# A change to a kernel

A Trainium2 kernel in raw Bass. Each change is traced through the code before it is run; then its result is given, and at the end why.

## The kernel

This version passes the check below. Parts that the changes do not touch are left out, as marked.

~~~python
from contextlib import ExitStack
import numpy as np
import concourse.bass as bass
from concourse import mybir
F32 = mybir.dt.float32
F32R = mybir.dt.float32r
BF16 = mybir.dt.bfloat16
I32 = mybir.dt.int32
U32 = mybir.dt.uint32
ALU = mybir.AluOpType
ACT = mybir.ActivationFunctionType
AX = mybir.AxisListType
MAGIC = 1.5 * 2.0**23
LN_EPS = 1e-5
XATTN_EPS = 1e-6
QUANT_FLOOR = 1e-5
PATCH_CLIP = 65536.0
def need(eng, sem, count):
    if isinstance(count, int) and count <= 0:
        return
    eng.wait_ge(sem, count)
def chain(eng, sem, count):
    done = [0]
    def link(ins, wait=need):
        done[0] += 1
        ins.then_inc(sem, 1)
        wait(eng, sem, count + done[0])
    return link
def build(nc, a, out):
    B, S, D = a["x"].shape
    J, C = a["ctx_2048"].shape[1:]
    INNER = a["L0_xattn_Wq"].shape[1]
    DH = a["L0_xattn_null_kv"].shape[1]
    H = INNER // DH
    F = a["L0_ffn_w1"].shape[0]
    E = a["L1_ffn_Wg"].shape[1]
    FF = a["L1_ffn_W1"].shape[2]
    assert S == 128 and D == 128 and C == 256 and DH == 64 and B % 4 == 0
    GB = 4
    NG = B // GB
    QH = H // 4
    JN = J + 1
    CC = C // 128
    FC = F // 128
    FFC = FF // 128
    SCALE = DH**-0.5
    CAP = B * S + 128
    TILES = 2 * B * S // 128 + E
    POWERS = 12
    CT_LAST = 4 * (NG - 2) + 3 + 8 + 1
    logp = np.float32(-0.001)
    dt = np.float32(-np.log(-np.expm1(logp)))
# ... lines 53 to 55 left out
    with ctx:
        def sb(name, shape, dtype=F32):
            return ctx.enter_context(nc.sbuf_tensor(name, shape, dtype))
        def sem(name):
            return ctx.enter_context(nc.semaphore(name))
        x_res = sb("x_res", [128, B, D])
        G = sb("G", [128, 2, GB, H, JN])
# ... lines 63 to 74 left out
        before = sb("before", [128, 128], BF16)
        ones_bf = sb("ones_bf", [128, 128], BF16)
        ident = sb("ident", [128, 128])
# ... lines 78 to 96 left out
        expert_no = sb("expert_no", [128, E])
        gp = sb("gp", [128, 5, B])
# ... lines 99 to 106 left out
        V = sb("V", [JN, 2, H, DH + 1])
# ... lines 108 to 124 left out
        hp = sb("hp", [J, D])
        dep = sb("dep", [J, D])
        pick = sb("pick", [J, S])
        xs = sb("xs", [128, 2, D])
        xsT = sb("xsT", [128, S])
        raw1, raw2, raw3, raw4, rawy = (sb(f"raw_{n}", [128, 6]) for n in ("x", "x2", "x3", "x4", "y"))
        mv1, mv2, mv3, mv4, mvy = (sb(f"mv_{n}", [128, 2]) for n in ("x", "x2", "x3", "x4", "y"))
        var1, var2, var3, var4, vary = (sb(f"var_{n}", [128, 1]) for n in ("x", "x2", "x3", "x4", "y"))
        r1, r2, r3, r4, ry = (sb(f"rstd_{n}", [128, 1]) for n in ("x", "x2", "x3", "x4", "y"))
# ... lines 134 to 146 left out
        first_row = sb("first_row", [128, E])
        row_of = sb("row_of", [128, E])
        row_pick = sb("row_pick", [128, 2, E])
        row_now = sb("row_now", [128, 2, 2], U32)
        row_all = sb("row_all", [128, B, 2])
        row_idx = sb("row_idx", [128, 2, GB * 2], U32)
        pad_row = sb("pad_row", [1, E], I32)
        tile_no = sb("tile_no", [1, TILES])
        tile_at = sb("tile_at", [1, 2, TILES], I32)
        n_rows = sb("n_rows", [128, 6, E])
        best_all = sb("best_all", [128, B, 2])
        at_all = sb("at_all", [128, B, 2])
        flat = G[:, :, :, :, :].rearrange("p a b h j -> p (a b h j)")
        taken = [0]
        def part(n):
            taken[0] += n
            assert taken[0] <= 2 * GB * H * JN
            return flat[:, taken[0] - n:taken[0]]
# ... lines 165 to 181 left out
        tile_f = ffn[0:1, :, :].rearrange("p a n -> p (a n)")[:, 2 * TILES * E:2 * TILES * E + 6 * TILES].rearrange("p (i t) -> p i t", i=6)
# ... lines 183 to 190 left out
        zero_row = sb("zero_row", [128, 128])
        plug = sb("plug", [B, S], BF16)
        with ExitStack() as first:
            def weights(name, shape):
                return first.enter_context(nc.sbuf_tensor(name, shape, F32R))
            A_hi = weights("A_hi", [128, CC, H, D])
            A_lo = weights("A_lo", [128, CC, H, D])
            wv_hi = weights("wv_hi", [128, CC, INNER])
        eb1 = sb("eb1", [128, E, FF])
        xt = sb("xt", [128, 4, D])
        xtT = sb("xtT", [128, 2, 128])
        hb = sb("hb", [128, 2, FF])
        hbT = sb("hbT", [128, 2, FFC, 128])
        ye = sb("ye", [128, 4, D])
        yg = sb("yg", [128, 2, GB, 2, D])
        move = yg[:, 0, :, :, :].rearrange("p b k d -> p (b k d)")[:, 0:2 * B * E].rearrange("p (r e) -> p r e", e=E)
        move_by = sb("move_by", [128, 2 * B])
        bank = [ctx.enter_context(nc.psum_tensor(f"bank{i}", [128, 512], F32)) for i in range(8)]
        SC, PT, AV, YH, GC, VO, T1, T2 = bank
        edge_d = nc.dram_tensor("edge_d", (B, S), F32, kind="Internal").ap()
        xe_d = nc.dram_tensor("xe_d", (E * CAP + 128, D), F32, kind="Internal").ap()
        ye_d = nc.dram_tensor("ye_d", (128 * TILES, D), F32, kind="Internal").ap()
        plug_d = nc.dram_tensor("plug_d", (B, S), BF16, kind="Internal").ap()
        ld_names = ["wq", "wk", "x0", "x1", "wv", "wout", "len", "small", "row", "edge", "plug_st", "plug", "moe"]
        ld = {n: sem(f"loaded_{n}") for n in ld_names}
# ... lines 216 to 220 left out
        prep_pool = sem("prep_pool")
# ... lines 222 to 231 left out
        names = """s_done pT_done av_done oT_done G_done V_done xT_done conv_done qT_done w2_done hT_done
# ... lines 233 to 237 left out
            c_soft c_norm c_y c_st c_h2 c_conv c_gate c_pool1 c_pool2 c_pool3 c_pool4 c_pooly c_poolc
            g_exp stored c_moe moe_sum mask_ready pos_done pos_taken row_ready so_far_ready c_row
            scattered0 scattered1 n_done rows_known tiles_known padded xt_in0 xt_in1 xt_in2 xt_in3 xT_out xT_in
            h_out hb_in hbT_out hbT_in y_out ye_in ye_st0 ye_st1 ye_st2 ye_st3 idx_ready got0 got1""".split()
        m = {n: sem(n) for n in names}
        raw_sem = [sem(f"raw_{n}") for n in ("y", "x", "x2", "x3", "x4", "c")]
        def valid(b, n=B):
            return not isinstance(b, int) or 0 <= b < n
        def apart(eng, sem, count):
            if isinstance(count, int) and count <= 0:
                return
            if not isinstance(count, int):
                at = counts[eng.engine]
                eng.reg_mov(at, count)
                count = at
            eng.wait_ge(main_ready, 1)
            eng.wait_ge(sem, count)
        def upto(n, last):
            return min(n, last) if isinstance(n, int) else n
        def back(b, q, k, d):
            return b + (q - d) // 4, (q - d) % 4, (k + (q - d) // 4) % 4
        def program(eng, slot):
            def group(g):
                for j in range(16):
                    slot(g, j // 4, j % 4, 4 * g + j // 4, 16 * g + j)
            for g in (-2, -1, 0, 1):
                group(g)
            with eng.Fori(2, NG - 1) as g:
                group(g)
            for g in (NG - 1, NG):
                group(g)
        counts = {e.engine: e.alloc_register(f"count_{i}") for i, e in enumerate((nc.vector, nc.gpsimd))}
        block = ctx.enter_context(nc.Block())
        SMALL = 17
        LEN_LOADS = 4
        NULL_LOADS = 4
        @block.sync
        def _(sp):
# ... lines 276 to 297 left out
            def slot(g, k, q, b, s):
                if q == 0:
                    if not isinstance(b, int) or 0 <= b + 9 < CT_LAST:
                        need(sp, m["cT_done"], b + 8)
                        sp.dma_start(rows[:, (k + 1) % 2, :], a["ctx_2048"][(b + 9) % B]).then_inc(ld_rows[(k + 1) % 2], 16)
                    if valid(b - 1):
                        need(sp, m["hp_ready"], b - 2)
                        sp.dma_start(patch[:, (k + 1) % 2, :], a["ctx_2048"][b - 1]).then_inc(ld_patch[(k + 1) % 2], 16)
# ... lines 306 to 311 left out
            sp.dma_start(b2r, a["L1_ffn_b2"].partition_broadcast(128)).then_inc(ld["moe"], 16)
            sp.wait_ge(m["G_done"], 16 * NG)
            sp.dma_start(eb1[:, :, :], a["L1_ffn_b1"].partition_broadcast(128)).then_inc(ld["moe"], 16)
            for i in range(2):
                sp.wait_ge(m[f"scattered{i}"], 16 * B)
            sp.dma_start(xe_d[E * CAP:E * CAP + 128, :], zero_row[:, :]).then_inc(m["padded"], 16)
            sp.wait_ge(m["rows_known"], 1)
            for e in range(E):
                at = sp.value_load(pad_row[0:1, e:e + 1], min_val=0, max_val=E * CAP - 128)
                sp.dma_start(xe_d[bass.ds(at, 128), :], zero_row[:, :]).then_inc(m["padded"], 16)
            sp.wait_ge(m["tiles_known"], 1)
            sp.wait_ge(m["padded"], 16 * (E + 1))
            def load_tile(u, j):
                at = sp.value_load(tile_at[0:1, 0, bass.ds(4 * u + j, 1)], min_val=0, max_val=E * CAP)
                sp.dma_start(xt[:, j, :], xe_d[bass.ds(at, 128), :]).then_inc(m[f"xt_in{j}"], 16)
            for j in range(4):
                load_tile(0, j)
            with sp.Fori(1, TILES // 4) as u:
                for j in range(4):
                    sp.wait_ge(m["xT_out"], 4 * u - 3 + j)
                    load_tile(u, j)
            out_v = out.rearrange("(t b) s d -> t s b d", b=GB)
            with sp.Fori(0, NG) as t:
                sp.wait_ge(m["moe_sum"], 2 * GB * (t + 1))
                sp.dma_start(out_v[t], x_res[:, bass.ds(GB * t, GB), :]).then_inc(m["stored"], 16)
            sp.wait_ge(m["stored"], 16 * NG)
        @block.gpsimd
        def _(pool):
            pool.memset(nullk[:, :], 0.0).then_inc(prep_pool, 1)
            pool.memset(V[:, :, :, :], 1.0).then_inc(prep_pool, 1)
            pool.memset(ident[:, :], 0.0).then_inc(prep_pool, 1)
            pool.memset(ones[:, :], 1.0).then_inc(prep_pool, 1)
            pool.memset(half[:, :], -0.5).then_inc(prep_pool, 1)
            pool.memset(xqT_hi[:, :].bitcast(F32), 0.0).then_inc(prep_pool, 1)
            pool.memset(xqT_lo[:, :].bitcast(F32), 0.0).then_inc(prep_pool, 1)
            pool.memset(scanT[:, :], 0.0).then_inc(prep_pool, 1)
            pool.memset(zero_row[:, :], 0.0).then_inc(prep_pool, 1)
            pool.wait_ge(prep_pool, 9)
            step = chain(pool, prep_pool, 9)
            step(pool.affine_select(out=ident[:, :], in_=ident[:, :], compare_op=ALU.not_equal, fill=1.0, base=0,
# ... lines 352 to 367 left out
            step(pool.affine_select(out=before[:, :], in_=ones_bf[:, :], compare_op=ALU.is_ge, fill=0.0, base=-1,
                                    pattern=[[1, 128]], channel_multiplier=-1))
            step(pool.iota(first_row[:, :], pattern=[[CAP, E]], base=0, channel_multiplier=0,
                           allow_small_or_imprecise_dtypes=True))
            step(pool.iota(tile_no[:, :], pattern=[[1, TILES]], base=0, channel_multiplier=0,
                           allow_small_or_imprecise_dtypes=True))
            def rstd(b, var, root, ready, sem_c, src, eps, stat):
                apart(pool, stat, b + 1)
                step = chain(pool, sem_c, b)
                step(pool.tensor_scalar(var[:, :], src, eps, None, ALU.add))
                pool.tensor_tensor(root[:, :], var[:, :], half[0:root.shape[0], :], ALU.pow).then_inc(ready, 1)
            def slot(g, k, q, b, s):
# ... lines 380 to 417 left out
                        step(pool.tensor_tensor(var3[:, :], ratio3[:, 2:3], half[:, :], ALU.pow))
                        pool.tensor_tensor(r3[:, :], var3[:, :], ratio3[:, 0:1], ALU.mult).then_inc(m["rs3"], 1)
                if q == 3 and valid(b - 4):
                    apart(pool, m["row_ready"], b - 3)
                    for i in range(2):
                        pool.indirect_dma_start(xe_d, bass.IndirectOffsetOnAxis(ap=row_now[:, k % 2, i:i + 1], axis=0),
                                                xs[:, k % 2, :], None).then_inc(m[f"scattered{k % 2}"], 16)
                if q == 3 and valid(b - 2):
                    apart(pool, m["z_ready"], b - 1)
                    need(pool, m["qT_done"], b - 2)
                    pool.tensor_scalar(q3[:, :], z3, -MAGIC, None, ALU.add).then_inc(m["q_ready"], 1)
            pool.wait_ge(ld["x0"], 16)
            pool.wait_ge(ld["x1"], 16)
            pool.wait_ge(shift_ready, 1)
            program(pool, slot)
            with pool.Fori(0, TILES // 4) as u:
                for j in range(4):
                    pool.wait_ge(m["ye_in"], 4 * u + j + 1)
                    pool.dma_start(ye_d.rearrange("(t r) d -> t r d", r=128)[4 * u + j], ye[:, j, :])\
                        .then_inc(m[f"ye_st{j}"], 16)
            for j in range(4):
                pool.wait_ge(m[f"ye_st{j}"], 16 * (TILES // 4))
            with pool.Fori(0, NG // 2) as u:
                for i in range(2):
                    apart(pool, m["idx_ready"], 2 * u + i + 1)
                    for jb in range(GB):
                        for kk in range(2):
                            pool.indirect_dma_start(yg[:, i, jb, kk, :], None, ye_d,
                                                    bass.IndirectOffsetOnAxis(ap=row_idx[:, i, 2 * jb + kk:2 * jb + kk + 1], axis=0))\
                                .then_inc(m[f"got{i}"], 16)
        JOBS = 21
        A_JOBS = range(6, 14)
        TAP_JOBS = range(17, 20)
        def a_job(n):
            r = (n - 6) % 4
            return (n - 6) // 4, 8 * (r // 2) + r % 2
        def low_parts(n):
            return sum(j in A_JOBS or j in TAP_JOBS for j in range(n))
        @block.tensor
        def _(pe):
            for n in range(JOBS):
# ... lines 459 to 461 left out
                if n < 2:
                    if n == 0:
                        pe.wait_ge(prep_pool, 17)
                        pe.wait_ge(ld["wq"], 16)
                    for i in range(4):
# ... lines 467 to 503 left out
            pe.wait_ge(ld["wout"], 16)
            pe.wait_ge(prep_split, 2)
            pe.wait_ge(main_ready, 1)
            pe.wait_ge(prep_pool, 17 + POWERS + 5)
            def split3(o, w_hi, w_lo, x_hi, x_lo, first, last):
                pe.matmul(o, w_lo, x_hi, start=first, stop=False)
                pe.matmul(o, w_hi, x_lo, start=False, stop=False)
                return pe.matmul(o, w_hi, x_hi, start=False, stop=last)
            def slot(g, k, q, b, s):
                if q == 3 and valid(b - 4):
# ... lines 514 to 516 left out
                    pe.matmul(AV[:, 264:264 + E], before[:, :], mask[:, :], start=True, stop=False)
                    pe.matmul(AV[:, 264:264 + E], ones_bf[:, :], so_far[:, :], start=False, stop=True).then_inc(m["pos_done"], 1)
                if valid(s - 2, 4 * B):
                    t = s - 2
# ... lines 521 to 580 left out
                if valid(g + 1, NG):
# ... lines 582 to 586 left out
                    for c in range(CC):
                        mm = split3(GC[:, 0:GB * J], A_hi[:, c, h, :], A_lo[:, c, h, :],
                                    ctxT_hi[:, (g + 1) % 2, c, :], ctxT_lo[:, (g + 1) % 2, c, :], c == 0, c == CC - 1)
                    mm.then_inc(m["G_done"], 1)
                if q == 0 and valid(b - 4):
                    need(pe, m["xs_ready"], b - 3)
                    need(pe, m["x4_ready"], b - 3)
                    pe.transpose(T2[:, 0:S], xs[:, k % 2, :], ident[:, :]).then_inc(m["T4_done"], 1)
                if q == 1:
                    if valid(b - 4):
                        need(pe, m["xsT_ready"], b - 3)
                        pe.matmul(T2[:, 0:E], xsT[:, :], w_gate[:, :], start=True, stop=True).then_inc(m["gate_done"], 1)
                    if not isinstance(b, int) or 0 <= b + 8 < CT_LAST:
                        need(pe, ld_rows[k % 2], 16 * (2 * g + (k + 8) // 2 + 1))
# ... lines 601 to 644 left out
            pe.wait_ge(m["pos_taken"], B)
            pe.matmul(AV[:, 264:264 + E], ones_bf[:, :], so_far[:, :], start=True, stop=True).then_inc(m["n_done"], 1)
            pe.wait_ge(ld["moe"], 64)
            pe.wait_ge(m["tiles_known"], 1)
            def transpose_rows(i, j):
                pe.wait_ge(m[f"xt_in{j % 4}"], 4 * (i - j % 4) + 16)
                need(pe, m["xT_in"], i - 1)
                pe.transpose(bank[j % 2][:, 0:128], xt[:, j % 4, :], ident[:, :]).then_inc(m["xT_out"], 1)
            def tile(i, j, n=TILES):
                def expert(lag):
                    return pe.value_load(tile_at[0:1, 1, bass.ds(i - lag, 1)] if not isinstance(i, int)
                                         else tile_at[0:1, 1, i - lag:i - lag + 1], min_val=0, max_val=E - 1)
                if valid(i, n):
                    e = expert(0)
                    pe.wait_ge(m["xT_in"], i + 1)
                    need(pe, m["hb_in"], i - 1)
                    pe.matmul(bank[2 + j % 2][:, :], xtT[:, j % 2, :], eW1[:, e, :], start=True, stop=True)\
                        .then_inc(m["h_out"], 1)
                if valid(i + 1, n):
                    transpose_rows(i + 1, j + 1)
                if valid(i - 2, n):
                    w = eW2[:, expert(2), :, :]
                    pe.wait_ge(m["hbT_in"], i - 1)
                    need(pe, m["ye_in"], i - 3)
                    for c in range(FFC):
                        mm = pe.matmul(bank[6 + j % 2][:, 0:D], hbT[:, j % 2, c, :], w[:, c, :], start=(c == 0), stop=(c == FFC - 1))
                    mm.then_inc(m["y_out"], 1)
                if valid(i - 1, n):
                    pe.wait_ge(m["hb_in"], i)
                    need(pe, m["hbT_in"], i - 2)
                    for c in range(FFC):
                        mm = pe.transpose(bank[4 + (j + 1) % 2][:, 128 * c:128 * c + 128], hb[:, (j + 1) % 2, 128 * c:128 * c + 128], ident[:, :])
                    mm.then_inc(m["hbT_out"], 1)
# ... lines 678 to 686 left out
        def _(act):
# ... lines 688 to 799 left out
            act.wait_ge(m["c_moe"], 1)
            act.activation(gp[:, 1, :], gp[:, 0, :], ACT.Exp).then_inc(m["g_exp"], 1)
            def tile(i, j, n=TILES):
                if valid(i, n):
                    act.wait_ge(m["xT_out"], i + 1)
                    need(act, m["h_out"], i - 1)
                    act.activation(xtT[:, j % 2, :], bank[j % 2][:, 0:128], ACT.Copy).then_inc(m["xT_in"], 1)
                if valid(i - 2, n):
                    act.wait_ge(m["hbT_out"], i - 1)
                    need(act, m["y_out"], i - 3)
                    act.activation(hbT[:, j % 2, :, :].rearrange("p c t -> p (c t)"), bank[4 + j % 2][:, :], ACT.Relu)\
                        .then_inc(m["hbT_in"], 1)
            for j in range(4):
                tile(j, j)
            with act.Fori(1, TILES // 4) as u:
                for j in range(4):
                    tile(4 * u + j, j)
            for j in range(2):
                tile(TILES + j, j)
        @block.vector
        def _(dve):
            step = chain(dve, prep_chain, 0)
            dve.wait_ge(ld["len"], 16 * LEN_LOADS)
            dve.wait_ge(prep_pool, 16)
            step(dve.tensor_scalar(len_f[:, :], len_i[:, :], PATCH_CLIP, -PATCH_CLIP, ALU.min, ALU.max))
            step(dve.tensor_tensor_scan(len_sum[:, :], len_f[:, :], zero_row[:, 0:J], 0.0, ALU.add, ALU.add))
# ... lines 826 to 828 left out
            step(dve.tensor_tensor(eq, len_sum[:, :].unsqueeze(1).broadcast_to([128, 32, J]),
                                   token_no[:, :].unsqueeze(2).broadcast_to([128, 32, J]), ALU.is_equal))
            dve.tensor_reduce(edge[:, :], eq, AX.X, ALU.max).then_inc(edge_ready, 1)
            dve.wait_ge(ld["small"], 16 * SMALL)
            dve.tensor_reduce(wsum[:, 0:1], w1, AX.XY, ALU.add, apply_absolute_value=True).then_inc(wsum_ready, 1)
            dve.tensor_reduce(wsum[:, 1:2], w2, AX.X, ALU.add, apply_absolute_value=True).then_inc(wsum_ready, 1)
            for n in A_JOBS:
                c, h0 = a_job(n)
# ... lines 837 to 872 left out
            def stats(b, src, raw, mv, ready, written=None):
                if written:
                    apart(dve, written, b + 1)
                dve.bn_stats(raw[:, :], src).then_inc(ready[0], 1)
                apart(dve, ready[0], b + 1)
                dve.bn_aggr(mv[:, :], raw[:, :]).then_inc(ready[1], 1)
            def norm_by(dst, src, mv, root):
                return dve.tensor_scalar(dst, src, mv[:, 0:1], root[:, 0:1], ALU.subtract, ALU.mult)
            def slot(g, k, q, b, s):
# ... lines 882 to 897 left out
                if valid(b):
                    sc = SC[:, 0:QH * JN].rearrange("p (h j) -> p h j", h=QH)
                    need(dve, m["s_done"], s + 1)
                    need(dve, m["exp_ready"], s - 1)
                    dve.tensor_reduce(top[:, q % 2, :], sc, AX.X, ALU.max).then_inc(m["c_soft"], 1)
                    dve.wait_ge(m["c_soft"], s + 1)
                    dve.tensor_tensor(shifted[:, q % 2, :, :], sc, top[:, q % 2, :].unsqueeze(2).broadcast_to([128, QH, JN]),
                                      ALU.subtract).then_inc(m["sub_ready"], 1)
                if q == 0:
                    if valid(b + 1):
                        stats(b + 1, x_res[:, b + 1, :], raw1, mv1, (raw_sem[1], m["st1"]))
                    if valid(b - 4):
                        need(dve, m["rs4"], b - 3)
                        need(dve, m["T4_done"], b - 5)
                        need(dve, m[f"scattered{k % 2}"], 32 * (2 * g + k // 2 - 2))
                        norm_by(xs[:, k % 2, :], x_res[:, b - 4, :], mv4, r4).then_inc(m["xs_ready"], 1)
                    if valid(b - 2):
                        need(dve, m["rsy"], b - 1)
                        need(dve, m["xb_ready"], b - 1)
                        norm_by(y1[:, :], YH[:, 0:D], mvy, ry).then_inc(m["y_taken"], 1)
                        dve.wait_ge(m["y_taken"], b - 1)
                        dve.tensor_tensor(y2[:, :], y1[:, :], ln_gain[:, :], ALU.mult).then_inc(m["c_y"], 1)
                        dve.wait_ge(m["c_y"], b - 1)
                        dve.tensor_tensor(x_res[:, b - 2, :], y2[:, :], xb[:, :], ALU.add).then_inc(m["x2_ready"], 1)
                        stats(b - 2, x_res[:, b - 2, :], raw2, mv2, (raw_sem[2], m["st2"]), m["x2_ready"])
                if q == 1:
                    if valid(b + 1):
                        need(dve, m["rs1"], b + 2)
                        need(dve, m["hT_done"], b + 1)
                        norm_by(h1[:, :], x_res[:, b + 1, :], mv1, r1).then_inc(m["h1_ready"], 1)
                    if valid(b - 3):
                        need(dve, m["w2_done"], b - 2)
# ... lines 930 to 951 left out
                if q == 2:
# ... lines 953 to 971 left out
                    if valid(b - 3):
                        need(dve, m["rs3"], b - 2)
                        need(dve, m["T3_done"], b - 3)
                        norm_by(h3[:, :], x_res[:, b - 3, :], mv3, r3).then_inc(m["h3_ready"], 1)
                        need(dve, m["L1_done"], b - 3)
                        dve.tensor_scalar(pick[:, :], plug_rows[:, b - 3, :], patch_no[:, :], None, ALU.is_equal)\
# ... lines 978 to 983 left out
                if q == 3:
                    if valid(b - 4):
                        need(dve, m["pos_done"], b - 3)
                        dve.tensor_tensor(row_of[:, :], AV[:, 264:264 + E], first_row[:, :], ALU.add).then_inc(m["pos_taken"], 1)
                        dve.tensor_tensor(so_far[:, :], so_far[:, :], mask[:, :], ALU.add).then_inc(m["so_far_ready"], 1)
                        dve.wait_ge(m["pos_taken"], b - 3)
                        dve.tensor_tensor(row_pick[:, :, :], chosen[:, :, :], row_of[:, :].unsqueeze(1).broadcast_to([128, 2, E]),
                                          ALU.mult).then_inc(m["c_row"], 1)
                        dve.wait_ge(m["c_row"], 3 * (b - 4) + 2)
                        dve.tensor_reduce(row_all[:, b - 4, :], row_pick[:, :, :], AX.X, ALU.add).then_inc(m["c_row"], 1)
                        apart(dve, m["c_row"], 3 * (b - 4) + 3)
                        dve.tensor_copy(row_now[:, k % 2, :], row_all[:, b - 4, :]).then_inc(m["row_ready"], 1)
                    if valid(b - 3):
                        need(dve, m["L1_done"], b - 2)
                        dve.scalar_tensor_tensor(x_res[:, b - 3, :], T2[:, 0:D], gates[:, 1:2], x_res[:, b - 3, :],
# ... lines 999 to 1015 left out
            n = [0]
            def row(ins):
                n[0] += 1
                ins.then_inc(m["c_moe"], 1)
                dve.wait_ge(m["c_moe"], n[0])
            row(dve.tensor_tensor(gp[:, 0, :], best_all[:, :, 1], best_all[:, :, 0], ALU.subtract))
            count, up, tiles, ends = (n_rows[:, i, :] for i in range(4))
            dve.wait_ge(m["n_done"], 1)
            row(dve.tensor_copy(count, AV[:, 264:264 + E]))
            dve.tensor_tensor(pad_row[:, :], n_rows[0:1, 0, :], first_row[0:1, :], ALU.add).then_inc(m["rows_known"], 1)
            row(dve.tensor_scalar(up, count, 1.0 / 128, 63.5 / 128, ALU.mult, ALU.add))
            row(dve.tensor_scalar(tiles, up, MAGIC, None, ALU.add))
            row(dve.tensor_scalar(tiles, tiles, -MAGIC, None, ALU.add))
            row(dve.tensor_tensor_scan(ends, tiles, zero_row[:, 0:E], 0.0, ALU.add, ALU.add))
            dve.wait_ge(m["q_ready"], B)
            dve.wait_ge(m["G_done"], 16 * NG)
            dve.wait_ge(m["V_done"], 4 * B)
            no_of = tile_no[:, :].unsqueeze(2).broadcast_to([1, TILES, E])
            row(dve.tensor_tensor(at_most, n_rows[0:1, 3, :].unsqueeze(1).broadcast_to([1, TILES, E]), no_of, ALU.is_le))
# ... lines 1035 to 1037 left out
            row(dve.tensor_tensor(tile_f[:, 2, :], tile_no[:, :], tile_f[:, 1, :], ALU.subtract))
            row(dve.tensor_scalar(tile_f[:, 3, :], tile_f[:, 0, :], float(CAP), None, ALU.mult))
            row(dve.scalar_tensor_tensor(tile_f[:, 4, :], tile_f[:, 2, :], 128.0, tile_f[:, 3, :], ALU.mult, ALU.add))
            row(dve.tensor_scalar(tile_at[:, 0, :], tile_f[:, 4, :], float(E * CAP), None, ALU.min))
            dve.tensor_scalar(tile_at[:, 1, :], tile_f[:, 0, :], float(E - 1), None, ALU.min).then_inc(m["tiles_known"], 1)
            dve.wait_ge(m["tiles_known"], 1)
            row(dve.tensor_tensor(n_rows[:, 4, :], ends, tiles, ALU.subtract))
            row(dve.scalar_tensor_tensor(n_rows[:, 5, :], n_rows[:, 4, :], 128.0, first_row[:, :], ALU.mult, ALU.subtract))
            row(dve.tensor_tensor(move, expert_no[:, :].unsqueeze(1).broadcast_to([128, 2 * B, E]),
                                  at_all[:, :, :].rearrange("p b k -> p (b k)").unsqueeze(2).broadcast_to([128, 2 * B, E]), ALU.is_equal))
            row(dve.tensor_tensor(move, move, n_rows[:, 5, :].unsqueeze(1).broadcast_to([128, 2 * B, E]), ALU.mult))
            row(dve.tensor_reduce(move_by[:, :], move, AX.X, ALU.add))
            all_rows = row_all[:, :, :].rearrange("p b k -> p (b k)")
            row(dve.tensor_tensor(all_rows, all_rows, move_by[:, :], ALU.add))
            dve.wait_ge(m["g_exp"], 1)
            row(dve.tensor_scalar(gp[:, 2, :], gp[:, 1, :], 1.0, None, ALU.add))
            row(dve.reciprocal(gp[:, 3, :], gp[:, 2, :]))
            row(dve.tensor_scalar(gp[:, 3, :], gp[:, 3, :], gates[:, 3:4], None, ALU.mult))
            row(dve.tensor_tensor(gp[:, 4, :], gp[:, 1, :], gp[:, 3, :], ALU.mult))
            dve.wait_ge(ld["moe"], 64)
            def tile(i, j, n=TILES):
                def expert(lag):
                    return dve.value_load(tile_at[0:1, 1, bass.ds(i - lag, 1)] if not isinstance(i, int)
                                          else tile_at[0:1, 1, i - lag:i - lag + 1], min_val=0, max_val=E - 1)
                if valid(i, n):
                    e = expert(0)
                    dve.wait_ge(m["h_out"], i + 1)
                    need(dve, m["hbT_out"], i - 1)
                    dve.tensor_tensor(hb[:, j % 2, :], bank[2 + j % 2][:, :], eb1[:, e, :], ALU.add).then_inc(m["hb_in"], 1)
                if valid(i - 2, n):
                    e = expert(2)
                    dve.wait_ge(m["y_out"], i - 1)
                    if not isinstance(i, int) or i >= 6:
                        dve.wait_ge(m[f"ye_st{(j + 2) % 4}"], 4 * (i - 2 - (j + 2) % 4) if isinstance(i, int) else 4 * (i - j) + (-16 + 16 * (j // 2)))
                    dve.tensor_tensor(ye[:, (j + 2) % 4, :], bank[6 + j % 2][:, 0:D], b2r[:, e, :], ALU.add).then_inc(m["ye_in"], 1)
            for j in range(8):
                tile(j, j)
            with dve.Fori(2, TILES // 4) as u:
                for j in range(4):
                    tile(4 * u + j, j)
            for j in range(2):
                tile(TILES + j, j)
            def index(t, i):
                dve.tensor_copy(row_idx[:, i, :].rearrange("p (b k) -> p b k", b=GB),
                                row_all[:, bass.ds(GB * t, GB), :] if not isinstance(t, int) else row_all[:, GB * t:GB * t + GB, :])\
                    .then_inc(m["idx_ready"], 1)
            def add(u, i, ahead):
                t = 2 * u + i
                dve.wait_ge(m[f"got{i}"], 16 * 2 * GB * (u + 1))
                for kk in range(2):
                    for jb in range(GB):
                        x_at = x_res[:, GB * t + jb, :]
                        dve.scalar_tensor_tensor(x_at, yg[:, i, jb, kk, :], gp[:, 3 + kk, bass.ds(GB * t + jb, 1)]
                                                 if not isinstance(t, int) else gp[:, 3 + kk, GB * t + jb:GB * t + jb + 1],
                                                 x_at, ALU.mult, ALU.add).then_inc(m["moe_sum"], 1)
                    dve.wait_ge(m["moe_sum"], 2 * GB * t + GB * (kk + 1))
                if ahead:
                    index(t + 2, i)
            index(0, 0)
            index(1, 1)
            with dve.Fori(0, NG // 2 - 1) as u:
                for i in range(2):
                    add(u, i, True)
            for i in range(2):
                add(NG // 2 - 1, i, False)
_INS = ["x", "ctx_2048", "mask_BxS2_if0", "g_xattn", "g_ffn", "L0_xattn_Wq", "L0_xattn_Wkv", "L0_xattn_null_kv",
        "L0_xattn_Wout", "L0_xattn_ln_scale", "L0_xattn_ln_bias", "L0_ffn_w1", "L0_ffn_conv_w", "L0_ffn_conv_b",
        "L0_ffn_w2", "L1_xattn_W_in", "L1_xattn_b_in", "L1_xattn_g_res", "L1_xattn_g_init", "L1_ffn_Wg", "L1_ffn_W1",
        "L1_ffn_b1", "L1_ffn_W2", "L1_ffn_b2"]
def kernel(**inputs):
# ... lines 1108 to 1111 left out
    for name in _INS:
        arr = np.ascontiguousarray(inputs[name])
        arrays[name] = arr
        handles[name] = nc.dram_tensor(name, arr.shape, mybir.dt.from_np(arr.dtype), kind="ExternalInput").ap()
    out = nc.dram_tensor("out", arrays["x"].shape, F32, kind="ExternalOutput").ap()
# ... lines 1117 to 1120 left out
~~~

## The check

Each version is built for the chip and then run in the instruction-level simulator with its race detector on. The run must end, and the outputs must be finite and agree with the reference within bounds. A version can fail by a data race, a semaphore race, a deadlock, NaN or inf, wrong values, a read of memory that it has not written, or a refusal by the build. The simulator fills memory that was never written with NaN and refuses most reads of bytes that still belong to an earlier tile. The race detector takes semaphore waits and drains, with what follows from them, as order. Queue order serves between TensorE's matmuls and transposes, except in the row-tile case below; on another engine it does not order a compute instruction's write after an earlier compute instruction's read, whatever the distance. It also counts as data races, when nothing orders them, two engines on one PSUM bank and 32-partition quadrant, reads included; two matmuls from different row tiles of one tiling mode into one bank and quadrant; and two Pool instructions in which different Q7 cores both read or both write the same 16 partitions, the cores being counted from each operand's start partition. A wait on an engine's compute instruction covers its earlier compute instructions. Most reads of SBUF or PSUM bytes last written under another tensor's name are refused, padding included.

## Change 1, to the kernel above

~~~diff
--- before.py
+++ after.py
@@ -46,6 +46,8 @@
     SCALE = DH**-0.5
     CAP = B * S + 128
     TILES = 2 * B * S // 128 + E
+    PADS = 2 * E
+    DX = D + 1
     POWERS = 12
     CT_LAST = 4 * (NG - 2) + 3 + 8 + 1
     logp = np.float32(-0.001)
@@ -125,7 +127,8 @@
         hp = sb("hp", [J, D])
         dep = sb("dep", [J, D])
         pick = sb("pick", [J, S])
-        xs = sb("xs", [128, 2, D])
+        xs = sb("xs", [128, 2, 2, DX])
+        result_row = sb("result_row", [128, B, 2])
         xsT = sb("xsT", [128, S])
         raw1, raw2, raw3, raw4, rawy = (sb(f"raw_{n}", [128, 6]) for n in ("x", "x2", "x3", "x4", "y"))
         mv1, mv2, mv3, mv4, mvy = (sb(f"mv_{n}", [128, 2]) for n in ("x", "x2", "x3", "x4", "y"))
@@ -148,12 +151,12 @@
         row_of = sb("row_of", [128, E])
         row_pick = sb("row_pick", [128, 2, E])
         row_now = sb("row_now", [128, 2, 2], U32)
-        row_all = sb("row_all", [128, B, 2])
-        row_idx = sb("row_idx", [128, 2, GB * 2], U32)
+        row_f = sb("row_f", [128, 2])
+        row_out = sb("row_out", [128, 4, 1], U32)
         pad_row = sb("pad_row", [1, E], I32)
         tile_no = sb("tile_no", [1, TILES])
         tile_at = sb("tile_at", [1, 2, TILES], I32)
-        n_rows = sb("n_rows", [128, 6, E])
+        n_rows = sb("n_rows", [1, 4, E])
         best_all = sb("best_all", [128, B, 2])
         at_all = sb("at_all", [128, B, 2])
         flat = G[:, :, :, :, :].rearrange("p a b h j -> p (a b h j)")
@@ -197,19 +200,18 @@
             A_lo = weights("A_lo", [128, CC, H, D])
             wv_hi = weights("wv_hi", [128, CC, INNER])
         eb1 = sb("eb1", [128, E, FF])
-        xt = sb("xt", [128, 4, D])
+        xt = sb("xt", [128, 4, DX])
         xtT = sb("xtT", [128, 2, 128])
         hb = sb("hb", [128, 2, FF])
         hbT = sb("hbT", [128, 2, FFC, 128])
         ye = sb("ye", [128, 4, D])
-        yg = sb("yg", [128, 2, GB, 2, D])
-        move = yg[:, 0, :, :, :].rearrange("p b k d -> p (b k d)")[:, 0:2 * B * E].rearrange("p (r e) -> p r e", e=E)
-        move_by = sb("move_by", [128, 2 * B])
+        pads = sb("pads", [128, PADS, DX])
+        yg = pads[:, :, :].rearrange("p t d -> p (t d)")[:, 0:4 * GB * D].rearrange("p (i b k d) -> p i b k d", i=2, b=GB, k=2)
         bank = [ctx.enter_context(nc.psum_tensor(f"bank{i}", [128, 512], F32)) for i in range(8)]
         SC, PT, AV, YH, GC, VO, T1, T2 = bank
         edge_d = nc.dram_tensor("edge_d", (B, S), F32, kind="Internal").ap()
-        xe_d = nc.dram_tensor("xe_d", (E * CAP + 128, D), F32, kind="Internal").ap()
-        ye_d = nc.dram_tensor("ye_d", (128 * TILES, D), F32, kind="Internal").ap()
+        xe_d = nc.dram_tensor("xe_d", (E * CAP + 128 * E, DX), F32, kind="Internal").ap()
+        ye_d = nc.dram_tensor("ye_d", (2 * B * S + 128 * PADS, D), F32, kind="Internal").ap()
         plug_d = nc.dram_tensor("plug_d", (B, S), BF16, kind="Internal").ap()
         ld_names = ["wq", "wk", "x0", "x1", "wv", "wout", "len", "small", "row", "edge", "plug_st", "plug", "moe"]
         ld = {n: sem(f"loaded_{n}") for n in ld_names}
@@ -238,7 +240,7 @@
             c_soft c_norm c_y c_st c_h2 c_conv c_gate c_pool1 c_pool2 c_pool3 c_pool4 c_pooly c_poolc
             g_exp stored c_moe moe_sum mask_ready pos_done pos_taken row_ready so_far_ready c_row
             scattered0 scattered1 n_done rows_known tiles_known padded xt_in0 xt_in1 xt_in2 xt_in3 xT_out xT_in
-            h_out hb_in hbT_out hbT_in y_out ye_in ye_st0 ye_st1 ye_st2 ye_st3 idx_ready got0 got1""".split()
+            h_out hb_in hbT_out hbT_in y_out ye_in ye_st0 ye_st1 ye_st2 ye_st3 pads_ready id_ready out_id got0 got1""".split()
         m = {n: sem(n) for n in names}
         raw_sem = [sem(f"raw_{n}") for n in ("y", "x", "x2", "x3", "x4", "c")]
         def valid(b, n=B):
@@ -314,21 +316,24 @@
             sp.dma_start(eb1[:, :, :], a["L1_ffn_b1"].partition_broadcast(128)).then_inc(ld["moe"], 16)
             for i in range(2):
                 sp.wait_ge(m[f"scattered{i}"], 16 * B)
-            sp.dma_start(xe_d[E * CAP:E * CAP + 128, :], zero_row[:, :]).then_inc(m["padded"], 16)
+            sp.wait_ge(m["pads_ready"], 2)
+            sp.dma_start(xe_d[E * CAP:E * CAP + 128 * E, :].rearrange("(t p) d -> p t d", p=128), pads[:, E:PADS, :])\
+                .then_inc(m["padded"], 16)
             sp.wait_ge(m["rows_known"], 1)
             for e in range(E):
                 at = sp.value_load(pad_row[0:1, e:e + 1], min_val=0, max_val=E * CAP - 128)
-                sp.dma_start(xe_d[bass.ds(at, 128), :], zero_row[:, :]).then_inc(m["padded"], 16)
+                sp.dma_start(xe_d[bass.ds(at, 128), :], pads[:, e, :]).then_inc(m["padded"], 16)
             sp.wait_ge(m["tiles_known"], 1)
             sp.wait_ge(m["padded"], 16 * (E + 1))
             def load_tile(u, j):
-                at = sp.value_load(tile_at[0:1, 0, bass.ds(4 * u + j, 1)], min_val=0, max_val=E * CAP)
+                at = sp.value_load(tile_at[0:1, 0, bass.ds(4 * u + j, 1)], min_val=0, max_val=E * CAP + 128 * (E - 1))
                 sp.dma_start(xt[:, j, :], xe_d[bass.ds(at, 128), :]).then_inc(m[f"xt_in{j}"], 16)
             for j in range(4):
                 load_tile(0, j)
             with sp.Fori(1, TILES // 4) as u:
                 for j in range(4):
                     sp.wait_ge(m["xT_out"], 4 * u - 3 + j)
+                    sp.wait_ge(m["out_id"], 4 * u - 3 + j)
                     load_tile(u, j)
             out_v = out.rearrange("(t b) s d -> t s b d", b=GB)
             with sp.Fori(0, NG) as t:
@@ -368,6 +373,8 @@
             step(pool.affine_select(out=before[:, :], in_=ones_bf[:, :], compare_op=ALU.is_ge, fill=0.0, base=-1,
                                     pattern=[[1, 128]], channel_multiplier=-1))
             step(pool.iota(first_row[:, :], pattern=[[CAP, E]], base=0, channel_multiplier=0,
+                           allow_small_or_imprecise_dtypes=True))
+            step(pool.iota(result_row[:, :, :], pattern=[[2 * S, B], [1, 2]], base=0, channel_multiplier=2,
                            allow_small_or_imprecise_dtypes=True))
             step(pool.iota(tile_no[:, :], pattern=[[1, TILES]], base=0, channel_multiplier=0,
                            allow_small_or_imprecise_dtypes=True))
@@ -418,10 +425,11 @@
                         step(pool.tensor_tensor(var3[:, :], ratio3[:, 2:3], half[:, :], ALU.pow))
                         pool.tensor_tensor(r3[:, :], var3[:, :], ratio3[:, 0:1], ALU.mult).then_inc(m["rs3"], 1)
                 if q == 3 and valid(b - 4):
+                    apart(pool, m["id_ready"], b - 3)
                     apart(pool, m["row_ready"], b - 3)
                     for i in range(2):
                         pool.indirect_dma_start(xe_d, bass.IndirectOffsetOnAxis(ap=row_now[:, k % 2, i:i + 1], axis=0),
-                                                xs[:, k % 2, :], None).then_inc(m[f"scattered{k % 2}"], 16)
+                                                xs[:, k % 2, i, :], None).then_inc(m[f"scattered{k % 2}"], 16)
                 if q == 3 and valid(b - 2):
                     apart(pool, m["z_ready"], b - 1)
                     need(pool, m["qT_done"], b - 2)
@@ -430,21 +438,23 @@
             pool.wait_ge(ld["x1"], 16)
             pool.wait_ge(shift_ready, 1)
             program(pool, slot)
+            pool.wait_ge(m["V_done"], 4 * B)
+            pool.wait_ge(m["G_done"], 16 * NG)
+            pool.memset(pads[:, :, :], 0.0).then_inc(m["pads_ready"], 1)
+            pool.wait_ge(m["pads_ready"], 1)
+            pool.iota(pads[:, :, D], pattern=[[128, PADS]], base=2 * B * S, channel_multiplier=1,
+                      allow_small_or_imprecise_dtypes=True).then_inc(m["pads_ready"], 1)
             with pool.Fori(0, TILES // 4) as u:
                 for j in range(4):
-                    pool.wait_ge(m["ye_in"], 4 * u + j + 1)
-                    pool.dma_start(ye_d.rearrange("(t r) d -> t r d", r=128)[4 * u + j], ye[:, j, :])\
+                    i = 4 * u + j
+                    apart(pool, m[f"xt_in{j}"], 16 * (u + 1))
+                    pool.tensor_copy(row_out[:, j, :], xt[:, j, D:DX]).then_inc(m["out_id"], 1)
+                    apart(pool, m["ye_in"], i + 1)
+                    apart(pool, m["out_id"], i + 1)
+                    pool.indirect_dma_start(ye_d, bass.IndirectOffsetOnAxis(ap=row_out[:, j, :], axis=0), ye[:, j, :], None)\
                         .then_inc(m[f"ye_st{j}"], 16)
             for j in range(4):
                 pool.wait_ge(m[f"ye_st{j}"], 16 * (TILES // 4))
-            with pool.Fori(0, NG // 2) as u:
-                for i in range(2):
-                    apart(pool, m["idx_ready"], 2 * u + i + 1)
-                    for jb in range(GB):
-                        for kk in range(2):
-                            pool.indirect_dma_start(yg[:, i, jb, kk, :], None, ye_d,
-                                                    bass.IndirectOffsetOnAxis(ap=row_idx[:, i, 2 * jb + kk:2 * jb + kk + 1], axis=0))\
-                                .then_inc(m[f"got{i}"], 16)
         JOBS = 21
         A_JOBS = range(6, 14)
         TAP_JOBS = range(17, 20)
@@ -504,7 +514,7 @@
             pe.wait_ge(ld["wout"], 16)
             pe.wait_ge(prep_split, 2)
             pe.wait_ge(main_ready, 1)
-            pe.wait_ge(prep_pool, 17 + POWERS + 5)
+            pe.wait_ge(prep_pool, 17 + POWERS + 6)
             def split3(o, w_hi, w_lo, x_hi, x_lo, first, last):
                 pe.matmul(o, w_lo, x_hi, start=first, stop=False)
                 pe.matmul(o, w_hi, x_lo, start=False, stop=False)
@@ -591,7 +601,7 @@
                 if q == 0 and valid(b - 4):
                     need(pe, m["xs_ready"], b - 3)
                     need(pe, m["x4_ready"], b - 3)
-                    pe.transpose(T2[:, 0:S], xs[:, k % 2, :], ident[:, :]).then_inc(m["T4_done"], 1)
+                    pe.transpose(T2[:, 0:S], xs[:, k % 2, 0, 0:D], ident[:, :]).then_inc(m["T4_done"], 1)
                 if q == 1:
                     if valid(b - 4):
                         need(pe, m["xsT_ready"], b - 3)
@@ -649,7 +659,7 @@
             def transpose_rows(i, j):
                 pe.wait_ge(m[f"xt_in{j % 4}"], 4 * (i - j % 4) + 16)
                 need(pe, m["xT_in"], i - 1)
-                pe.transpose(bank[j % 2][:, 0:128], xt[:, j % 4, :], ident[:, :]).then_inc(m["xT_out"], 1)
+                pe.transpose(bank[j % 2][:, 0:128], xt[:, j % 4, 0:D], ident[:, :]).then_inc(m["xT_out"], 1)
             def tile(i, j, n=TILES):
                 def expert(lag):
                     return pe.value_load(tile_at[0:1, 1, bass.ds(i - lag, 1)] if not isinstance(i, int)
@@ -816,6 +826,15 @@
                     tile(4 * u + j, j)
             for j in range(2):
                 tile(TILES + j, j)
+            for j in range(4):
+                act.wait_ge(m[f"ye_st{j}"], 16 * (TILES // 4))
+            y_v = ye_d[0:2 * B * S, :].rearrange("(t b p k) d -> t p b k d", b=GB, p=S, k=2)
+            for i in range(2):
+                act.dma_start(yg[:, i, :, :, :], y_v[i]).then_inc(m[f"got{i}"], 16)
+            with act.Fori(1, NG // 2) as u:
+                for i in range(2):
+                    act.wait_ge(m["moe_sum"], 2 * GB * (2 * u + i - 1))
+                    act.dma_start(yg[:, i, :, :, :], y_v[2 * u + i]).then_inc(m[f"got{i}"], 16)
         @block.vector
         def _(dve):
             step = chain(dve, prep_chain, 0)
@@ -910,7 +929,9 @@
                         need(dve, m["rs4"], b - 3)
                         need(dve, m["T4_done"], b - 5)
                         need(dve, m[f"scattered{k % 2}"], 32 * (2 * g + k // 2 - 2))
-                        norm_by(xs[:, k % 2, :], x_res[:, b - 4, :], mv4, r4).then_inc(m["xs_ready"], 1)
+                        norm_by(xs[:, k % 2, :, 0:D], x_res[:, b - 4, :].unsqueeze(1).broadcast_to([128, 2, D]), mv4, r4)\
+                            .then_inc(m["xs_ready"], 1)
+                        dve.tensor_copy(xs[:, k % 2, :, D], result_row[:, b - 4, :]).then_inc(m["id_ready"], 1)
                     if valid(b - 2):
                         need(dve, m["rsy"], b - 1)
                         need(dve, m["xb_ready"], b - 1)
@@ -990,9 +1011,9 @@
                         dve.tensor_tensor(row_pick[:, :, :], chosen[:, :, :], row_of[:, :].unsqueeze(1).broadcast_to([128, 2, E]),
                                           ALU.mult).then_inc(m["c_row"], 1)
                         dve.wait_ge(m["c_row"], 3 * (b - 4) + 2)
-                        dve.tensor_reduce(row_all[:, b - 4, :], row_pick[:, :, :], AX.X, ALU.add).then_inc(m["c_row"], 1)
+                        dve.tensor_reduce(row_f[:, :], row_pick[:, :, :], AX.X, ALU.add).then_inc(m["c_row"], 1)
                         apart(dve, m["c_row"], 3 * (b - 4) + 3)
-                        dve.tensor_copy(row_now[:, k % 2, :], row_all[:, b - 4, :]).then_inc(m["row_ready"], 1)
+                        dve.tensor_copy(row_now[:, k % 2, :], row_f[:, :]).then_inc(m["row_ready"], 1)
                     if valid(b - 3):
                         need(dve, m["L1_done"], b - 2)
                         dve.scalar_tensor_tensor(x_res[:, b - 3, :], T2[:, 0:D], gates[:, 1:2], x_res[:, b - 3, :],
@@ -1021,12 +1042,12 @@
             row(dve.tensor_tensor(gp[:, 0, :], best_all[:, :, 1], best_all[:, :, 0], ALU.subtract))
             count, up, tiles, ends = (n_rows[:, i, :] for i in range(4))
             dve.wait_ge(m["n_done"], 1)
-            row(dve.tensor_copy(count, AV[:, 264:264 + E]))
+            row(dve.tensor_copy(count, AV[0:1, 264:264 + E]))
             dve.tensor_tensor(pad_row[:, :], n_rows[0:1, 0, :], first_row[0:1, :], ALU.add).then_inc(m["rows_known"], 1)
             row(dve.tensor_scalar(up, count, 1.0 / 128, 63.5 / 128, ALU.mult, ALU.add))
             row(dve.tensor_scalar(tiles, up, MAGIC, None, ALU.add))
             row(dve.tensor_scalar(tiles, tiles, -MAGIC, None, ALU.add))
-            row(dve.tensor_tensor_scan(ends, tiles, zero_row[:, 0:E], 0.0, ALU.add, ALU.add))
+            row(dve.tensor_tensor_scan(ends, tiles, zero_row[0:1, 0:E], 0.0, ALU.add, ALU.add))
             dve.wait_ge(m["q_ready"], B)
             dve.wait_ge(m["G_done"], 16 * NG)
             dve.wait_ge(m["V_done"], 4 * B)
@@ -1038,17 +1059,9 @@
             row(dve.tensor_tensor(tile_f[:, 2, :], tile_no[:, :], tile_f[:, 1, :], ALU.subtract))
             row(dve.tensor_scalar(tile_f[:, 3, :], tile_f[:, 0, :], float(CAP), None, ALU.mult))
             row(dve.scalar_tensor_tensor(tile_f[:, 4, :], tile_f[:, 2, :], 128.0, tile_f[:, 3, :], ALU.mult, ALU.add))
-            row(dve.tensor_scalar(tile_at[:, 0, :], tile_f[:, 4, :], float(E * CAP), None, ALU.min))
+            row(dve.tensor_copy(tile_at[:, 0, :], tile_f[:, 4, :]))
             dve.tensor_scalar(tile_at[:, 1, :], tile_f[:, 0, :], float(E - 1), None, ALU.min).then_inc(m["tiles_known"], 1)
             dve.wait_ge(m["tiles_known"], 1)
-            row(dve.tensor_tensor(n_rows[:, 4, :], ends, tiles, ALU.subtract))
-            row(dve.scalar_tensor_tensor(n_rows[:, 5, :], n_rows[:, 4, :], 128.0, first_row[:, :], ALU.mult, ALU.subtract))
-            row(dve.tensor_tensor(move, expert_no[:, :].unsqueeze(1).broadcast_to([128, 2 * B, E]),
-                                  at_all[:, :, :].rearrange("p b k -> p (b k)").unsqueeze(2).broadcast_to([128, 2 * B, E]), ALU.is_equal))
-            row(dve.tensor_tensor(move, move, n_rows[:, 5, :].unsqueeze(1).broadcast_to([128, 2 * B, E]), ALU.mult))
-            row(dve.tensor_reduce(move_by[:, :], move, AX.X, ALU.add))
-            all_rows = row_all[:, :, :].rearrange("p b k -> p (b k)")
-            row(dve.tensor_tensor(all_rows, all_rows, move_by[:, :], ALU.add))
             dve.wait_ge(m["g_exp"], 1)
             row(dve.tensor_scalar(gp[:, 2, :], gp[:, 1, :], 1.0, None, ALU.add))
             row(dve.reciprocal(gp[:, 3, :], gp[:, 2, :]))
@@ -1077,29 +1090,18 @@
                     tile(4 * u + j, j)
             for j in range(2):
                 tile(TILES + j, j)
-            def index(t, i):
-                dve.tensor_copy(row_idx[:, i, :].rearrange("p (b k) -> p b k", b=GB),
-                                row_all[:, bass.ds(GB * t, GB), :] if not isinstance(t, int) else row_all[:, GB * t:GB * t + GB, :])\
-                    .then_inc(m["idx_ready"], 1)
-            def add(u, i, ahead):
+            def add(u, i):
                 t = 2 * u + i
-                dve.wait_ge(m[f"got{i}"], 16 * 2 * GB * (u + 1))
+                dve.wait_ge(m[f"got{i}"], 16 * (u + 1))
                 for kk in range(2):
                     for jb in range(GB):
                         x_at = x_res[:, GB * t + jb, :]
-                        dve.scalar_tensor_tensor(x_at, yg[:, i, jb, kk, :], gp[:, 3 + kk, bass.ds(GB * t + jb, 1)]
-                                                 if not isinstance(t, int) else gp[:, 3 + kk, GB * t + jb:GB * t + jb + 1],
+                        dve.scalar_tensor_tensor(x_at, yg[:, i, jb, kk, :], gp[:, 3 + kk, bass.ds(GB * t + jb, 1)],
                                                  x_at, ALU.mult, ALU.add).then_inc(m["moe_sum"], 1)
                     dve.wait_ge(m["moe_sum"], 2 * GB * t + GB * (kk + 1))
-                if ahead:
-                    index(t + 2, i)
-            index(0, 0)
-            index(1, 1)
-            with dve.Fori(0, NG // 2 - 1) as u:
+            with dve.Fori(0, NG // 2) as u:
                 for i in range(2):
-                    add(u, i, True)
-            for i in range(2):
-                add(NG // 2 - 1, i, False)
+                    add(u, i)
 _INS = ["x", "ctx_2048", "mask_BxS2_if0", "g_xattn", "g_ffn", "L0_xattn_Wq", "L0_xattn_Wkv", "L0_xattn_null_kv",
         "L0_xattn_Wout", "L0_xattn_ln_scale", "L0_xattn_ln_bias", "L0_ffn_w1", "L0_ffn_conv_w", "L0_ffn_conv_b",
         "L0_ffn_w2", "L1_xattn_W_in", "L1_xattn_b_in", "L1_xattn_g_res", "L1_xattn_g_init", "L1_ffn_Wg", "L1_ffn_W1",
~~~

### Trace

1. The hunks, in order.
 - Constants `PADS = 2 * E` and `DX = D + 1` are added.
 - `xs` becomes [128,2,2,DX] and `result_row` is new.
 - `row_all` and `row_idx` go, `row_f` and `row_out` (four slots, U32) come, and `n_rows` shrinks to one partition and four rows.
 - `xt` is widened to DX. `pads` is new, and `yg` is a view of it. `move` and `move_by` go.
 - `xe_d` gets rows of DX and 128*E spare rows. `ye_d` gets 2*B*S + 128*PADS rows.
 - Semaphores: `idx_ready` goes; `pads_ready`, `id_ready`, `out_id` come.
 - SP: pad DMAs read `pads`, the limit of `load_tile` is larger, and there are two more waits, on `pads_ready` and `out_id`.
 - Pool: an iota in the preparation, a wait on `id_ready`, `memset` and `iota` on `pads`, and a scatter to `ye_d` through `row_out`. The gather is removed.
 - PE: prep count 6, and transposes read `0:D`.
 - ACT: plain loads of `yg` from `ye_d`.
 - DVE: double-width `norm_by`, id copy, `row_f`, one-partition counts, no `min` on `tile_at[:, 0, :]`, moved-row arithmetic removed, and `add` in one loop.

2. Preparation. One `step` is added before `tile_no`, so the final count rises by one, as 5 to 6 says. DVE reads `result_row` only after `need(dve, m["rs4"], b - 3)`. Pool increments that after its whole prep chain, and each `step` waits. This orders the read.

3. Writing `xs`. The destination is [128,2,128] with row step 129, and the source is a broadcast of [128,128]; both have 256 elements. The buffer was last used by b-6. `T4_done >= b-5` covers that transpose, and the `scattered` wait covers both scatters. The id copy follows these waits. Pool waits `id_ready >= b-3`, which covers `norm_by` too, before reading 129 columns. The new operand closes.

4. `row_f` has one slot. Is the copy of block b-5 ordered before the reduce of b-4? The wait `c_row >= 3*(b-4)+2` is met by the `row_pick` multiply of b-4, a DVE instruction later than that copy. A wait on a compute instruction covers earlier compute instructions of its engine, so the order holds.

5. Space and overlay. `xs` grows by 1040 bytes, `pads` for E = 8 is 8256 against 8192, and `row_all` and `result_row` cancel. The total cannot be formed from the printed parts. `yg` needs 2048 elements, and 16*129 = 2064 suffices if E is 8; the value of E is not printed. `pads` may lie over the freed `A_lo` and `wv_hi`. Pool waits `V_done >= 4*B` and `G_done >= 16*NG` before `memset`, so their readers are finished.

6. `pads`. The memset increments 1, Pool waits 1, and the iota writes column D and increments to 2. Its values are 2*B*S + 128*t + p. SP waits 2 before every pad DMA. There is no name conflict, since `yg` is the same tensor.

7. Ids and addresses. `result_row` gives 256*b + 2*p + k, and `y_v` splits rows as (t b p k), the same number. Counts sum to 2*B*S, so used tiles are at least 2*B and at most E tiles are spare. The largest spare start is E*CAP + 128*(E-1), and 128 rows from it end at the size of `xe_d`. Rounding checks: count 128 gives 1.496 to 1; count 129 gives 1.504 to 2. Pad ids of a partial expert tile and of spare tiles are distinct, so no scatter repeats a row, which the Trainium skill's DMA page demands. Every real row of `ye_d` is written once.

8. `n_rows`. `count` reads `AV[0:1, ...]` after `n_done`. `pad_row`, the scan and `at_most` use partition 0 only. The printed uses agree; lines 1035 to 1037 are left out.

9. Deadlock? Load n waits `xT_out` and `out_id` at n-3. Pool waiting for `ye_in` of tile i has already copied ids 0..i, so tiles up to i+4 can load. PE reaches the output matmul of i after the transpose of i+3, which needs only id i-1. The first trips work: tiles 0..3 load freely, and tile 4 needs `out_id >= 1`, which comes before Pool waits for `ye_in`. No cycle.

10. Column D of `xt`. Pool reads it after `xt_in{j} >= 16*(u+1)`. SP reloads the slot only after `out_id >= 4*u-3+j`, exactly the copy of the previous tile there. This closes.

11. `row_out`, a slot reused every four tiles. The write is `pool.tensor_copy(row_out[:, j, :], xt[:, j, D:DX])`. The earlier reader is the indirect DMA of tile i-4, whose completion is `ye_st{j}`. Is it complete before the write?
 - Take tile 4, slot 0. Pool has waited `xt_in0 >= 32` and, in tile 3, `ye_in >= 4` and `out_id >= 4`.
 - `xt_in0 = 32` comes from a load that waited `xT_out >= 1` and `out_id >= 1`. Neither includes scatter 0.
 - `ye_in = 4` is the addition for tile 3, made at DVE step 5. The `ye_st` wait begins at `i >= 6`, so it includes no scatter.
 - The first wait on `ye_st0` is at DVE step 6, before `ye_in = 5`. Pool waits for that only after the tile 4 copy.
 - A middle trip, tile 12: `ye_in >= 12` is tile 11, whose addition waited for scatter 7. Scatter 8, which uses slot 0, is not covered. The last trip is the same, one tile short.

12. Could the offset read belong to the Pool instruction and not to the DMA? Then the wait `out_id >= i`, met by the copy of i-1, would cover it. The Trainium skill's DMA page says that Q7 cores generate the descriptors, and that the ordering an author has is the completion semaphore. It does not say when the offsets are read. Old `row_now` and `row_idx` were rewritten only after `scattered` or `got` of their reader. The new code has no such wait.

13. `ye` itself is safe: DVE waits for scatter i-4 before writing tile i, so `ye_st{j}` also has one DMA in flight.

14. ACT loads. All four `ye_st` totals are awaited before the first read. Reload of slot i waits `moe_sum >= 8*(2u+i-1)`, the sum of the previous use; for u=1, i=0 that is 8. `got{i}` reaches 16*(u+1) with one DMA in flight. Pad DMAs finished before any tile load, so `yg` may overwrite `pads`. ACT issues these as ordinary copies, legal on that queue.

15. Weighing. Arithmetic, bounds and waits hold elsewhere. The one access without a completion wait is the rewrite of `row_out` from tile 4 on, against the offset read of the scatter four tiles before. If the detector counts the offsets as read until the DMA completes, it reports a data race on every schedule. If it counts them as read at issue, the `out_id` wait covers it and the kernel passes. A data race is the forecast, with real doubt.

Verdict before the run: it fails with a data race (chance of passing: 46 in 100).

### Result

The version failed with a data race.

~~~text
RaceCondition: Single-core race (core 0)
WRITE(row_out) without proper synchronization with prior op READ(row_out) that updates ye_st0 to 16, but this WRITE only waited on ye_st0 >= 0.
Prior Instruction I-1883 :  PL DMACopy out=[dt.float32@ye_d_set:[[128, 10240], [1, 128]]] in=[dt.float32@ye_set:[[512, 128], [1, 128]], dt.uint32@row_out_set:[[4, 128], [1, 1]], R[Pool_last_index_1881]] queue=qPoolDynamic mode=Copy oob_is_err=True cce_op=AluOpType.bypass single_packet=False ant_dge_precooked=False  update:S[ye_st0]+=16
Current Instruction I-1870 :  PL TensorCopy wait:S[xt_in0]>=R[Pool_count_1] out=[dt.uint32@row_out_set:[[4, 128], [1, 1]]] in=[dt.float32@xt_set+128:[[516, 128], [1, 1]]]  update:S[out_id]++1
~~~

## Trying a fix

Step 11 found it: the message's `TensorCopy` waits only on `xt_in0` and rewrites the `row_out` that the earlier `DMACopy`, which raises `ye_st0` to 16, reads as offsets. The copy needs `ye_st{j} >= 16 * u` on Pool, since the wait inside DVE comes too late for it.

~~~diff
--- before.py
+++ after.py
@@ -448,4 +448,5 @@
                 for j in range(4):
                     i = 4 * u + j
+                    apart(pool, m[f"ye_st{j}"], 16 * u)
                     apart(pool, m[f"xt_in{j}"], 16 * (u + 1))
                     pool.tensor_copy(row_out[:, j, :], xt[:, j, D:DX]).then_inc(m["out_id"], 1)
~~~

Each slot's copy now follows the full completion of its last scatter; on the first trip the count is 0 and passes. Pool issued that scatter itself, so no cycle arises, and each `ye_st{j}` still has one DMA in flight. No space changes. The remaining risk lies behind the first message: the `yg` loads over `pads`, the last sums, or rounding, none yet shown by a run. Their printed waits close, so a pass is likely. Chance of passing: 84 in 100.

The patched version passed the check.

The run confirms that the wait on `ye_st{j}` closes the race and that none was hidden behind it in the simulator; the patched version was not run on a chip. The patch cures the fault. It gives up the overlap of a slot's id copy, and of the load that follows it through `out_id`, with the slot's last scatter. Pool is one place: a wait on `ye_st{j}` in SP before `load_tile(u, j)` could also order the copy.

## Why change 1 failed

The rule comes from the message: for the checker, an indirect DMA's read of its offsets stays open until the increment that it makes on completion, so whatever rewrites the offsets has to be ordered after that increment. Before the change no offset tile stood here: a plain `dma_start` stored `ye`, and each rewrite of `row_idx` followed the `got{i}` count of its gathers. Harm on a chip is unclear and not run.

The trace in hindsight. The forecast was right. Step 11 decided it, and its numbers recount and hold. The result settles the doubt of steps 12 and 15 for the checker: the offsets count as read until the DMA completes. For the chip it stays open. The pass of the patched version agrees with the trace, which named no second fault. Steps 7 and 8 rest partly on left-out lines of the tile arithmetic. Step 4 rests partly on an unprinted third `c_row` increment per block, and step 5 forms no space total.

To carry over. When a change adds an indirect DMA whose offset tile is rewritten in rotation, check that each rewrite is ordered after the completion of the DMA that last read that slot, even where the copy and the DMA are both issued from Pool.
